# A change to a kernel

A Trainium2 kernel in Tile. Each change is traced through the code before it is run; then its result is given, and at the end why.

## The inputs

From the reference program:

~~~python
kernel_name = 'mk_adj_seq_d2_adj_512_4fa527'
~~~

The reference program's inputs, by name, type and shape:

~~~text
x: float32 [2708, 512]
adj: int32 [2708, 2708]
L0_gnn_Wq: float32 [512, 512]
L0_gnn_bq: float32 [512]
L0_gnn_Wk: float32 [512, 512]
L0_gnn_bk: float32 [512]
L0_gnn_Wv: float32 [512, 512]
L0_gnn_bv: float32 [512]
L0_gnn_Wo: float32 [512, 512]
L0_gnn_bo: float32 [512]
L0_gnn_W1: float32 [2048, 512]
L0_gnn_b1: float32 [2048]
L0_gnn_W2: float32 [512, 2048]
L0_gnn_b2: float32 [512]
L0_gnn_ln1_g: float32 [512]
L0_gnn_ln1_b: float32 [512]
L0_gnn_ln2_g: float32 [512]
L0_gnn_ln2_b: float32 [512]
L1_gnn_Wq: float32 [512, 512]
L1_gnn_bq: float32 [512]
L1_gnn_Wk: float32 [512, 512]
L1_gnn_bk: float32 [512]
L1_gnn_Wv: float32 [512, 512]
L1_gnn_bv: float32 [512]
L1_gnn_Wo: float32 [512, 512]
L1_gnn_bo: float32 [512]
L1_gnn_W1: float32 [2048, 512]
L1_gnn_b1: float32 [2048]
L1_gnn_W2: float32 [512, 2048]
L1_gnn_b2: float32 [512]
L1_gnn_ln1_g: float32 [512]
L1_gnn_ln1_b: float32 [512]
L1_gnn_ln2_g: float32 [512]
L1_gnn_ln2_b: float32 [512]
~~~

## The kernel

This version passes the check below. Parts that the changes do not touch are left out, as marked.

~~~python
from contextlib import ExitStack
import concourse.bass as bass
import concourse.tile as tile
from concourse import mybir
from concourse.masks import make_identity
from concourse._compat import with_exitstack
F32 = mybir.dt.float32
I32 = mybir.dt.int32
U16 = mybir.dt.uint16
BF16 = mybir.dt.bfloat16
AF = mybir.ActivationFunctionType
ALU = mybir.AluOpType
AX = mybir.AxisListType
PSUM = bass.MemoryType.PSUM
DRAM = bass.MemoryType.DRAM
P = 128
DM = 512
NH = 8
DK = DM // NH
FF = 2048
NC = DM // P
NP = NH // 2
NFC = FF // P
TB = 512
KB = 512
EPS = 1e-5
NEG = -1.0e9
LOWEST = -3.0e38
SAFE = 60.0
LIST = 24
SEG = 247
CAPS = (22, 14, 13, 12, 12, 11, 11, 10, 10, 9, 9, 9, 9, 8, 8, 8, 7, 7, 7, 6, 5, 3)
SLOTS = 2
# ... lines 34 to 40 stand in the diff
OWN = 11
EARLY = 3
PACE = (0.62, 0.72)
@with_exitstack
def by_rows(ctx: ExitStack, tc: tile.TileContext, x, xT, adj, layers, out):
    nc = tc.nc
    N = x.shape[0]
    NT = (N + P - 1) // P
    NKB = (N + KB - 1) // KB
    blocks = [(b, min(TB, N - b)) for b in range(0, N, TB)]
    const = ctx.enter_context(tc.tile_pool(name="const", bufs=1))
    big = ctx.enter_context(tc.tile_pool(name="big", bufs=1))
    dram = ctx.enter_context(tc.tile_pool(name="dram", bufs=1, space=DRAM))
    ident = const.tile([P, P], F32, name="ident")
    make_identity(nc, ident)
    mhalf = const.tile([P, 1], F32, name="mhalf")
    nc.gpsimd.memset(mhalf, -0.5)
    qT_d = dram.tile([DM, N], F32, name="qT_d")
    cT_d = dram.tile([DM, N], F32, name="cT_d")
    x1_d = dram.tile([N, DM], F32, name="x1_d")
    x1T_d = dram.tile([DM, N], F32, name="x1T_d")
    def chunked(ap):
        return ap.rearrange("(c p) n -> p c n", p=P)
# ... lines 64 to 67 left out
    def project(w, srcT):
        kT = big.tile([P, NP, N], F32, tag="kT", name="kT")
        v = big.tile([P, NT, DM], F32, tag="v", name="v")
        with tc.tile_pool(name="pw", bufs=1) as pw, tc.tile_pool(
            name="px", bufs=3
        ) as px, tc.tile_pool(name="pp", bufs=4, space=PSUM) as pp:
            xs = {}
            def load(i):
                b, bw = blocks[i]
# ... lines 77 to 80 left out
            for n in ("Wk", "Wq", "Wv"):
                wt[n] = pw.tile([P, NC, DM], F32, tag=n, name=n)
                nc.sync.dma_start(out=wt[n], in_=chunked(w[n]))
            bk = pw.tile([P, NC], F32, name="bk")
            nc.sync.dma_start(out=bk, in_=w["bk"])
            bq = pw.tile([P, NC], F32, name="bq")
            nc.sync.dma_start(out=bq, in_=w["bq"])
            bv = spread(pw, w["bv"], "bv")
            for i, (b, bw) in enumerate(blocks):
                if i + 1 < len(blocks):
                    load(i + 1)
                xg = xs.pop(i)
                for m in range(NC):
                    ps = pp.tile([P, TB], F32, tag="ps", name="ps")
                    for c in range(NC):
                        nc.tensor.matmul(
                            ps[:, :bw],
                            wt["Wk"][:, c, m * P : (m + 1) * P],
# ... lines 99 to 102 left out
                    nc.scalar.activation(
                        kT[:, m, b : b + bw], ps[:, :bw], AF.Identity, bias=bk[:, m : m + 1]
                    )
                qs = px.tile([P, NC, TB], F32, tag="qs", name="qs", bufs=2)
                for m in range(NC):
                    ps = pp.tile([P, TB], F32, tag="ps", name="ps")
                    for c in range(NC):
                        nc.tensor.matmul(
                            ps[:, :bw],
                            wt["Wq"][:, c, m * P : (m + 1) * P],
# ... lines 113 to 116 left out
                    nc.vector.tensor_scalar(
                        qs[:, m, :bw], ps[:, :bw], bq[:, m : m + 1], DK**-0.5, ALU.add, ALU.mult
                    )
                nc.gpsimd.dma_start(out=chunked(qT_d)[:, :, b : b + bw], in_=qs[:, :, :bw])
                for t0 in range(0, bw, P):
                    r = min(P, bw - t0)
                    ps = pp.tile([P, TB], F32, tag="ps", name="ps")
                    for c in range(NC):
                        nc.tensor.matmul(
                            ps[:r, :DM],
                            xg[:, c, t0 : t0 + r],
                            wt["Wv"][:, c, :],
# ... lines 129 to 133 left out
    def attend(kT, v):
        with tc.tile_pool(name="aq", bufs=2) as aq, tc.tile_pool(
            name="am", bufs=2
        ) as am, tc.tile_pool(name="asc", bufs=4) as asc, tc.tile_pool(
            name="apt", bufs=6
        ) as apt, tc.tile_pool(name="asm", bufs=4) as asm, tc.tile_pool(
            name="ps_s", bufs=2, space=PSUM
        ) as ps_s, tc.tile_pool(name="ps_t", bufs=2, space=PSUM) as ps_t, tc.tile_pool(
            name="ps_c", bufs=2, space=PSUM
        ) as ps_c:
# ... lines 144 to 158 left out
            def scores(t, j):
                r = min(P, N - t * P)
                qt, mk = ready[t]
                s = [asc.tile([P, NT * P], F32, tag="s", name="s") for _ in range(2)]
# ... lines 163 to 165 left out
                for c in range(NKB):
                    k0, kw = c * KB, min(KB, N - c * KB)
                    ps = ps_s.tile([P, 2, KB], F32, tag="ps", name="ps")
                    for a in range(2):
                        hd = slice(a * DK, (a + 1) * DK)
# ... lines 171 to 177 left out
                    for a in range(2):
                        nc.vector.tensor_tensor_reduce(
# ... lines 180 to 182 left out
                            scale=1.0,
# ... lines 184 to 201 left out
                rb = asm.tile([P, 2, DK], F32, tag="rb", name="rb")
                nc.vector.tensor_copy(rb[:r], ri[:r].unsqueeze(2).to_broadcast([r, 2, DK]))
                return s, rb
            def weigh(t, j, s, rb, ct):
# ... lines 206 to 208 left out
                def flip(g):
                    pts = []
                    n = min(4, NT - g)
                    for a in range(2):
# ... lines 213 to 224 left out
                        pts.append(pt)
                    return g, n, pts
                def add(g, n, pts):
                    for i in range(n):
                        kt = g + i
                        kw = min(P, N - kt * P)
                        for a in range(2):
                            h = 2 * j + a
                            nc.tensor.matmul(
                                cp[a * DK : (a + 1) * DK, :r],
                                v[:kw, kt, h * DK : (h + 1) * DK],
# ... lines 236 to 247 left out
                for g in range(0, NT, 4):
                    now = flip(g)
                    if before is not None:
                        add(*before)
                    before = now
# ... lines 253 to 256 left out
            def finish(t, j, s, rb, ct):
                weigh(t, j, s, rb, ct)
                if j == NP - 1:
                    q0, r = t * P, min(P, N - t * P)
                    nc.gpsimd.dma_start(out=chunked(cT_d)[:, :, q0 : q0 + r], in_=ct[:, :, :r])
            prepare(0)
            pending = None
            for t in range(NT):
                ct = aq.tile([P, NP, P], F32, tag="ct", name="ct")
                for j in range(NP):
                    sr = scores(t, j)
                    if pending is not None:
                        finish(*pending)
# ... lines 270 to 272 left out
            finish(*pending)
    def feed_forward(w, src, dst, dstT):
        w1 = big.tile([P, NC, FF], F32, tag="kT", name="w1")
        w2 = big.tile([P, NFC, DM], F32, tag="v", name="w2")
        with tc.tile_pool(name="fw", bufs=1) as fw, tc.tile_pool(
            name="fx", bufs=2
        ) as fx, tc.tile_pool(name="fh", bufs=NFC) as fh, tc.tile_pool(
            name="fs", bufs=4
        ) as fs, tc.tile_pool(name="ps_o", bufs=2, space=PSUM) as ps_o, tc.tile_pool(
            name="ps_t", bufs=2, space=PSUM
        ) as ps_t, tc.tile_pool(name="ps_f", bufs=3, space=PSUM) as ps_f:
# ... lines 284 to 288 left out
            b1 = fw.tile([P, NFC], F32, name="b1")
            nc.sync.dma_start(out=b1, in_=w["b1"])
            inputs = {}
            def load(i):
                b, bw = blocks[i]
# ... lines 294 to 296 left out
                for t0 in range(0, bw, P):
# ... lines 298 to 301 left out
                    xs.append(xt)
                inputs[i] = (cg, xs)
            load(0)
            for f in range(0, FF, DM):
                nc.sync.dma_start(out=w1[:, :, f : f + DM], in_=chunked(w["W1"])[:, :, f : f + DM])
            for f in range(0, NFC, 4):
                nc.sync.dma_start(
                    out=w2[:, f : f + 4, :], in_=chunked(w["W2"])[:, f : f + 4, :]
# ... lines 310 to 327 left out
            def flip(z, r, to, t0):
# ... lines 329 to 331 left out
                nc.scalar.copy(to[:, :, t0 : t0 + r], tp[:, :, :r])
            def after_attention(i):
                b, bw = blocks[i]
                cg, xs = inputs.pop(i)
                hs = []
                for n, t0 in enumerate(range(0, bw, P)):
# ... lines 338 to 350 left out
                    hs.append(h)
                return hs
            def turn(i, hs):
                b, bw = blocks[i]
                hT = fx.tile([P, NC, TB], F32, tag="hT", name="hT")
                for n, t0 in enumerate(range(0, bw, P)):
# ... lines 357 to 360 left out
            def hidden(i, hT):
                b, bw = blocks[i]
                fts = []
                for f in range(NFC):
                    ps = ps_f.tile([P, TB], F32, tag="pf", name="pf")
                    for c in range(NC):
                        nc.tensor.matmul(
                            ps[:, :bw],
                            w1[:, c, f * P : (f + 1) * P],
# ... lines 370 to 374 left out
                    nc.scalar.activation(ft[:, :bw], ps[:, :bw], AF.Relu, bias=b1[:, f : f + 1])
                    fts.append(ft)
                return fts
            def finish(i, hs, fts):
                b, bw = blocks[i]
                oT = None
                if dstT is not None:
                    oT = fx.tile([P, NC, TB], F32, tag="cg", name="oT")
                for n, t0 in enumerate(range(0, bw, P)):
                    r = min(P, bw - t0)
                    ps = ps_o.tile([P, DM], F32, tag="po", name="po")
                    for f in range(NFC):
                        nc.tensor.matmul(
                            ps[:r],
                            fts[f][:, t0 : t0 + r],
                            w2[:, f, :],
                            start=(f == 0),
                            stop=(f == NFC - 1),
                        )
                    z = fs.tile([P, DM], F32, tag="z", name="z", bufs=3)
                    nc.vector.tensor_tensor(z[:r], ps[:r], hs[n][:r], ALU.add)
                    norm(z, r, g2, e2)
                    nc.gpsimd.dma_start(out=dst[b + t0 : b + t0 + r, :], in_=z[:r])
                    if oT is not None:
                        flip(z, r, oT, t0)
                if oT is not None:
                    nc.gpsimd.dma_start(out=chunked(dstT)[:, :, b : b + bw], in_=oT[:, :, :bw])
            hs = after_attention(0)
            hT = turn(0, hs)
            for i in range(len(blocks)):
                more = i + 1 < len(blocks)
# ... lines 406 to 409 left out
                if more:
                    hT = turn(i + 1, hs_next)
                finish(i, hs, fts)
                if more:
                    hs = hs_next
    for n, w in enumerate(layers):
        last = n == len(layers) - 1
        kT, v = project(w, xT if n == 0 else x1T_d)
        attend(kT, v)
        feed_forward(w, x if n == 0 else x1_d, out if last else x1_d, None if last else x1T_d)
@with_exitstack
def by_edges(ctx: ExitStack, tc: tile.TileContext, x, xT, adj, layers, out, good):
    nc = tc.nc
    N = x.shape[0]
    NT = (N + P - 1) // P
    LW = N - (NT - 1) * P
    NL = len(layers)
# ... lines 427 to 434 left out
    dram = ctx.enter_context(tc.tile_pool(name="dram", bufs=1, space=DRAM))
    wts = ctx.enter_context(tc.tile_pool(name="wts", bufs=1))
    rows = ctx.enter_context(tc.tile_pool(name="rows", bufs=1))
    small = ctx.enter_context(tc.tile_pool(name="small", bufs=4))
    dn = ctx.enter_context(tc.tile_pool(name="dn", bufs=2))
# ... lines 440 to 442 left out
    own = {}
    at = None
# ... lines 445 to 458 left out
    zT_d = [None] + [dram.tile([NT, P, NC, P], F32, name=f"zT_d{n}") for n in range(1, NL)]
# ... lines 460 to 463 left out
    def matrix(w, name, tag):
        src = chunked(w[name])
        t = wts.tile([P, src.shape[1], src.shape[2]], F32, tag=tag, name=tag)
        k = max(1, src.shape[1] // 4)
        for c in range(0, src.shape[1], k):
            nc.sync.dma_start(out=t[:, c : c + k, :], in_=src[:, c : c + k, :])
        return t
# ... lines 471 to 474 left out
    def given_column(w, name):
        t = small.tile([P, NC], F32, tag=name, name=name, bufs=1)
        nc.sync.dma_start(out=t, in_=w[name])
        return t
    def turned_row(col, name, scale):
        t = rows.tile([P, DM], F32, tag=name, name=name)
        dg = dn.tile([P, NC, P], F32, tag="row", name="dg", bufs=3)
        for c in range(NC):
            nc.vector.tensor_scalar(
                dg[:, c, :], ident, col[:, c : c + 1], scale, ALU.mult, ALU.mult
            )
        yield t
        pr = ps.tile([P, DM], F32, tag="g", name="pr")
        for c in range(NC):
            nc.tensor.matmul(pr[:, c * P : (c + 1) * P], ones, dg[:, c, :], start=True, stop=True)
        nc.vector.tensor_copy(t, pr)
# ... lines 491 to 495 left out
    def finish(steps):
        for _ in steps:
            pass
    def column(w, name):
        t = small.tile([P, NC], F32, tag=name, name=name, bufs=1)
# ... lines 501 to 504 left out
    def lists_of(pa):
# ... lines 506 to 558 left out
        def kept():
            t, tops = full.pop(0)
            nc.gpsimd.tensor_copy(eighth[: size(t), t, :], tops[: size(t), :, 7])
        def lists(t):
            q0, r = t * P, size(t)
            aj = pa.tile([P, N], I32, tag="aj", name="aj")
            if len(full) > 1:
                kept()
# ... lines 567 to 573 left out
            for k, (m, mw) in enumerate(parts):
                nc.vector.max(out=tops[:r, k, :], in_=code[:r, m : m + mw])
            full.append((t, tops))
# ... lines 577 to 588 left out
        def counted():
            while full:
                kept()
# ... lines 592 to 627 left out
            while step < LIST:
                nxt = pa.tile([P, LIST], F32, tag=f"run{k}", name=f"run{k}", bufs=1)
                nc.vector.tensor_copy(nxt[:, :step], run[:, :step])
                nc.vector.tensor_tensor(
                    nxt[:, step:], run[:, step:], run[:, : LIST - step], ALU.add
                )
                run, step, k = nxt, 2 * step, k + 1
# ... lines 635 to 642 left out
        def ranked(hot, before, half):
            at = pa.tile([P, NT], F32, tag="at", name="at", bufs=1)
            for h in range(2):
# ... lines 646 to 668 left out
                nc.vector.tensor_reduce(at[:, ts], hot[:, ts, :], AX.X, ALU.add)
            ranks = pa.tile([P, NT], I32, tag="ranks", name="ranks", bufs=1)
            nc.vector.tensor_copy(ranks, at)
            moved = []
            for t in range(NT):
# ... lines 674 to 680 left out
                    oob_is_err=False,
                )
                tc.declare_no_dep(move.ins, group="moved", reason="no two tokens have one rank")
                tc.add_to_no_dep_group("moved", move.ins)
                moved.append(move)
            back = nc.gpsimd.dma_start(
                out=new[:, : NT - 1, :],
                in_=rec_d[: (NT - 1) * P, :].rearrange("(g p) c -> p g c", p=P),
            )
            rest = nc.gpsimd.dma_start(out=new[:LW, NT - 1, :], in_=rec_d[(NT - 1) * P :, :])
            for load in (back, rest):
                for move in moved:
                    tc.add_manual_dep(
                        load.ins,
                        move.ins.name,
                        mybir.DependencyInfo(
                            mybir.DependencyClass.Sync, mybir.DependencyReason.DATA
                        ),
                        reason="every list is in its place",
                    )
            nc.gpsimd.tensor_copy(ident_i, new[:, :, LIST])
        def listed():
# ... lines 703 to 709 stand in the diff
            b = i % XBS * XB
            bw = min(XB, N - b)
            t = wts.tile([P, NC, XB], F32, tag=f"w1_{5 + i % 3}", name="xg")
            nc.sync.dma_start(out=t[:, :, :bw], in_=chunked(xT)[:, :, b : b + bw])
            xg.append(t)
        def tokens(t, again):
            i, c0 = t * P // XB, t * P % XB
            if c0 == 0 and len(xg) < 2 * XBS:
                load()
            xs = xg[i + again * XBS]
            return lambda c: xs[:, c, c0 : c0 + size(t)]
        cols = given_column(w, "bq"), given_column(w, "bk")
        load()
        wk = matrix(w, "Wk", "wk")
        turning = turned_row(cols[1], "bk", 1.0)
        bk = next(turning)
        finish(turning)
        wv = matrix(w, "Wv", "wv")
        pa = tc.tile_pool(name="pa", bufs=2)
        lists, counted, ranked, listed = lists_of(pa.__enter__())
        done, before = 0, None
        for t in range(NT):
            r = size(t)
            xs = tokens(t, 0)
            kv = wts.tile([P, 2 * DM], F32, tag=f"w2_{5 + t % 3}", name="kvs")
            k = project(xs, r, wk, "k")
            nc.vector.tensor_tensor(kv[:r, :DM], k[:r], bk[:r], ALU.add)
            v = project(xs, r, wv, "v")
            nc.scalar.copy(kv[:r, DM:], v[:r])
            if before:
                nc.scalar.dma_start(**before)
            before = dict(out=kv_d[0][t * P : t * P + r, :], in_=kv[:r])
            if t == 0:
                load()
            while done < min(NT, 1 + LEAD * t):
                lists(done)
# ... lines 746 to 751 stand in the diff
                wq = matrix(w, "Wq", "wq")
                turning = turned_row(cols[0], "bq", DK**-0.5)
                bq = next(turning)
                finish(turning)
        nc.scalar.dma_start(**before)
        return bq, wq, listed, pa, tokens
    def first_queries(bq, wq, listed, pa, tokens, meanwhile):
        nonlocal at
        xrs = [own_rows(g) for g in blocks[0]]
        made = []
        def written():
            t, qs = made.pop(0)
            if t + 2 < NT:
                out = q_d[0][t * P : (t + 2) * P, :].rearrange("(two p) c -> p two c", p=P)
                nc.sync.dma_start(out=out, in_=qs)
                return
            for i in range(2):
                r = size(t + i)
                nc.sync.dma_start(out=q_d[0][(t + i) * P : (t + i) * P + r, :], in_=qs[:r, i])
        for t in range(NT):
            r = size(t)
            q = project(tokens(t, 1), r, wq, "q")
            if t % 2 == 0:
                qs = wts.tile([P, 2, DM], F32, tag=f"w2_{5 + t // 2 % 3}", name="qs")
                made.append((t, qs))
            nc.vector.scalar_tensor_tensor(
                qs[:r, t % 2], q[:r], DK**-0.5, bq[:r], ALU.mult, ALU.add
            )
            if len(made) > 2:
                written()
            if t == OWN - 1:
# ... lines 783 to 794 stand in the diff
            written()
    def own_rows(g):
        r = size(g)
        xr = dn.tile([P, DM], F32, tag="row", name="xr", bufs=3)
        gather(xr[:r], x, ident_i[:r, g : g + 1])
        return xr
    def turned_own(g, xr):
# ... lines 802 to 816 stand in the diff
        longer, most, least = sc[:, :NT], sc[:, NT : NT + 1], sc[:, NT + 1 : NT + 3]
        nc.vector.memset(least, 0.0)
        for g in range(NT):
            nc.gpsimd.tensor_copy(longer[:, g : g + 1], minus[:, g, CAPS[g] : CAPS[g] + 1])
        nc.vector.tensor_reduce(most, longer, AX.X, ALU.max)
        nc.vector.tensor_scalar(flags[:, 1:2], most, 0.0, None, ALU.is_lt)
        nc.vector.tensor_reduce(least[:, 0:1], minus[:, : NT - 1, 0], AX.X, ALU.min)
        nc.vector.tensor_copy(least[:LW, 1:2], minus[:LW, NT - 1, 0:1])
        nc.vector.tensor_scalar(flags[:, 2:4], least, 0.0, None, ALU.is_equal)
    def fetch(n, to, table, g):
        r = size(g)
        if n == 0:
            gather(to[:r], table, ident_i[:r, g : g + 1])
        else:
            nc.sync.dma_start(out=to[:r], in_=table[g * P : g * P + r, :])
    def gather(to, table, s):
        nc.gpsimd.indirect_dma_start(
            out=to,
            out_offset=None,
            in_=table[:, :],
            in_offset=bass.IndirectOffsetOnAxis(ap=s, axis=0),
            bounds_check=N - 1,
            oob_is_err=False,
        )
    def asked(n, g):
        r = size(g)
        if g in own:
            return own.pop(g)
        q = at.tile([P, DM], F32, tag="q", name="q", bufs=QB)
        if n == 0 and g not in blocks[1]:
            gather(q[:r], q_d[0], ident_i[:r, g : g + 1])
        else:
            table = q_own if n == 0 else q_d[n]
            nc.sync.dma_start(out=q[:r], in_=table[g * P : g * P + r, :])
        return q
# ... lines 852 to 856 left out
    class Tile:
        def __init__(self, g, q):
            self.g, self.r, self.q = g, size(g), q
            self.sc = at.tile([P, LIST, NH], F32, tag="sc", name="sc", bufs=2)
            self.p = at.tile([P, LIST, NH], F32, tag="p", name="p", bufs=2)
            self.acc = None
        def weights(self, kv, s0, c):
            r = self.r
            nc.vector.tensor_tensor(
                kv[:r, :c, :DM],
                kv[:r, :c, :DM],
# ... lines 868 to 870 left out
            nc.vector.tensor_reduce(
                self.sc[:r, s0 : s0 + c, :],
                kv[:r, :c, :DM].rearrange("p s (h d) -> p s h d", d=DK),
# ... lines 874 to 876 left out
        def weigh(self, kv, s0, c):
            r, g, p = self.r, self.g, self.p
            if s0 == 0:
                self.acc = at.tile([P, SLOTS, DM], F32, tag="acc", name="acc", bufs=2)
# ... lines 881 to 885 left out
            to = self.acc[:r] if s0 == 0 else kv[:r, :, DM:]
            for i in range(1, c):
                for h in range(NH):
                    hd = slice(h * DK, (h + 1) * DK)
                    nc.scalar.activation(
                        to[:, i, hd],
                        kv[:r, i, DM + h * DK : DM + (h + 1) * DK],
                        AF.Copy,
                        scale=p[:r, s0 + i, h : h + 1],
                    )
            nc.vector.tensor_tensor(
                to[:, 0, :].rearrange("p (h d) -> p h d", d=DK),
                kv[:r, 0, DM:].rearrange("p (h d) -> p h d", d=DK),
                p[:r, s0, :].unsqueeze(2).to_broadcast([r, NH, DK]),
                ALU.mult,
            )
            if s0:
                nc.vector.tensor_tensor(
                    self.acc[:r, :c, :], self.acc[:r, :c, :], kv[:r, :c, DM:], ALU.add
                )
        def sums(self, peak):
            r, g, S, acc, wide = self.r, self.g, CAPS[self.g], self.acc, self.wide
            while wide > 1:
# ... lines 909 to 920 left out
            su = small.tile([P, NH], F32, tag="su", name="su")
# ... lines 922 to 926 left out
        def divided(self):
            r = self.r
            cx = at.tile([P, DM], F32, tag="cx", name="cx", bufs=CXB)
            for h in range(NH):
                hd = slice(h * DK, (h + 1) * DK)
                nc.scalar.activation(
                    cx[:r, hd], self.acc[:r, 0, hd], AF.Copy, scale=self.su[:r, h : h + 1]
                )
            return cx
    def loads(n):
        ready = []
        for g, s0, c in (chunk for g in order for chunk in chunks_of(g)):
            r = size(g)
            kv = at.tile([P, SLOTS, 2 * DM], F32, tag="kv", name="kv", bufs=KVB)
            for s in range(s0, s0 + c):
                gather(kv[:r, s - s0, :], kv_d[n], idx[:r, g, s : s + 1])
            ready.append(kv)
            if len(ready) > EARLY:
                yield ready.pop(0)
        yield from ready
    def norm(z, r, gain, shift):
        st = small.tile([P, 6], F32, tag="st", name="st")
        nc.vector.bn_stats(st[:r], z[:r])
        mv = small.tile([P, 2], F32, tag="mv", name="mv")
        nc.vector.bn_aggr(mv[:r], st[:r])
        va = small.tile([P, 1], F32, tag="va", name="va")
        nc.vector.tensor_scalar(va[:r], mv[:r, 1:2], EPS, None, ALU.add)
        rd = small.tile([P, 1], F32, tag="rd", name="rd")
# ... lines 955 to 957 left out
        )
        nc.vector.scalar_tensor_tensor(z[:r], z[:r], rd[:r], shift[:r], ALU.mult, ALU.add)
    def flip(z, r, to, shift=None):
        tp = ps.tile([P, NC, P], F32, tag="g", name="tp")
        for c in range(NC):
            nc.tensor.transpose(tp[:, c, :r], z[:r, c * P : (c + 1) * P], ident[:r, :r])
        if shift is None:
            nc.scalar.copy(to, tp[:, :, :r])
            return
        for c in range(NC):
            nc.scalar.activation(
                to[:, c, :], tp[:, c, :r], AF.Identity, bias=shift[:, c : c + 1]
            )
    class Layer:
        def __init__(self, n, w):
            self.n, self.w, self.w1, self.w2, self.due = n, w, [], [], None
        def load_first(self):
            w = self.w
            self.wo = matrix(w, "Wo", "wo")
            self.bv = column(w, "bv")
            if self.n == 0:
                self.bo = row(w, "bo")
# ... lines 980 to 986 stand in the diff
            nc.sync.dma_start(
                out=t, in_=chunked(self.w["W1"])[:, :, 2 * P * j : 2 * P * (j + 1)]
            )
            self.w1.append(t)
        def load_w2(self, j):
            t = wts.tile([P, 2, DM], F32, tag=f"w2_{j}", name="w2")
            nc.sync.dma_start(out=t, in_=chunked(self.w["W2"])[:, 2 * j : 2 * j + 2, :])
            self.w2.append(t)
        def load_second(self, temp):
            w = self.w
            def sum_of(one, tag, other):
                t, u = row(w, one, tag), temp()
                nc.sync.dma_start(out=u, in_=other.to_broadcast([P, DM]))
                nc.vector.tensor_tensor(t, t, u, ALU.add)
                return t
            self.e1b2 = sum_of("ln1_b", "e1b2", w["b2"])
            self.g2 = row(w, "ln2_g")
            if self.n == NL - 1:
                self.e2 = row(w, "ln2_b", "e2")
            else:
                self.e2 = sum_of("ln2_b", "e2", layers[self.n + 1]["bo"])
        def load_next(self):
            nxt = layers[self.n + 1]
# ... lines 1010 to 1017 stand in the diff
            for i, g in enumerate(tiles):
# ... lines 1019 to 1030 stand in the diff
            r = size(g)
            q = project(lambda c: zT[:, c, :r], r, self.wq, "q")
            qs = dn.tile([P, DM], F32, tag="row", name="qs", bufs=3)
            nc.vector.scalar_tensor_tensor(
                qs[:r], q[:r], DK**-0.5, self.bq[:r], ALU.mult, ALU.add
            )
            self.kept()
            self.due = (g, qs)
        def kept(self):
            if self.due:
                g, qs = self.due
                r = size(g)
                nc.sync.dma_start(out=q_d[self.n][g * P : g * P + r, :], in_=qs[:r])
            self.due = None
        def attended(self, block, got):
            cTs, hs = [], []
            for g in block:
                r = size(g)
                cx = got.pop(g)
                cT = dn.tile([P, NC, P], F32, tag="cT", name="cT", bufs=3)
                flip(cx, r, cT[:, :, :r], self.bv)
                xb = dn.tile([P, DM], F32, tag="row", name="xb", bufs=3)
                fetch(self.n, xb, x if self.n == 0 else xb_d[self.n], g)
                cTs.append((g, r, cT, xb))
            yield
            for g, r, cT, xb in cTs:
                o = project(lambda c: cT[:, c, :r], r, self.wo, "o")
                h = dn.tile([P, DM], F32, tag="h", name="h", bufs=4)
# ... lines 1059 to 1062 left out
                hs.append(h)
                yield
            yield hs
        def turned(self, block, hs):
            hT = dn.tile([P, NC, 2 * P], F32, tag="hT", name="hT", bufs=1)
            c0 = 0
            for g, h in zip(block, hs):
# ... lines 1070 to 1073 left out
        def feed_forward(self, block, hs, hT):
            w = sum(size(g) for g in block)
            accs = [ps_a.tile([P, DM], F32, tag=f"a{i}", name=f"a{i}") for i in range(len(block))]
            fts = []
            def second(f):
                c0 = 0
                for g, a in zip(block, accs):
                    r = size(g)
                    nc.tensor.matmul(
                        a[:r],
                        fts[f][:, c0 : c0 + r],
                        self.w2[f // 2][:, f % 2, :],
                        start=(f == 0),
                        stop=(f == NFC - 1),
                    )
                    c0 += r
            for f in range(NFC):
                pf = ps_f.tile([P, 2 * P], F32, tag="f", name="pf")
                for c in range(NC):
                    nc.tensor.matmul(
                        pf[:, :w],
                        self.w1[f // 2][:, c, f % 2 * P : f % 2 * P + P],
# ... lines 1096 to 1099 left out
                ft = dn.tile([P, 2 * P], F32, tag="ft", name="ft", bufs=4)
                nc.scalar.activation(ft[:, :w], pf[:, :w], AF.Relu, bias=self.b1[:, f : f + 1])
                fts.append(ft)
                if f > 1:
                    second(f - 2)
                yield None
            second(NFC - 2)
            second(NFC - 1)
            zs = []
            for g, a, h in zip(block, accs, hs):
# ... lines 1110 to 1122 left out
                zs.append(z)
            yield zs
        def keys_values(self, block, zs):
            n = self.n + 1
            kvs = at.tile([P, SLOTS, 2 * DM], F32, tag="kv", name="kvs", bufs=KVB)
            zTs = []
            for g, z in zip(block, zs):
                r = size(g)
                zT = dn.tile([P, NC, P], F32, tag="cT", name="zT", bufs=3)
                if r < P:
                    nc.gpsimd.memset(zT, 0.0)
                flip(z, r, zT[:, :, :r], self.nbo)
                zTs.append(zT)
            yield
            for i, (g, z, zT) in enumerate(zip(block, zs, zTs)):
                r = size(g)
                kv = kvs[:, i, :]
                k = project(lambda c: zT[:, c, :r], r, self.kv[0], "k")
                nc.vector.tensor_tensor(kv[:r, :DM], k[:r], self.bk[:r], ALU.add)
                v = project(lambda c: zT[:, c, :r], r, self.kv[1], "v")
                nc.scalar.copy(kv[:r, DM:], v[:r])
                nc.sync.dma_start(out=zT_d[n][g], in_=zT)
                nc.sync.dma_start(out=xb_d[n][g * P : g * P + r, :], in_=z[:r])
                yield
            for i, g in enumerate(block):
# ... lines 1148 to 1151 left out
                    in_=kvs[:r, i, :],
                    in_offset=None,
                    bounds_check=N - 1,
                    oob_is_err=False,
                )
            yield
    now = Layer(0, layers[0])
    blocks = [(NT - 1, NT - 2)] + [
        (i, NT - 3 - i) for i in (*range(5, 8), *range(5), *range(8, NT // 2 - 1))
    ]
    NB = len(blocks)
    order = [g for block in blocks for g in block]
    def attend(n, got):
        peak = small.tile([P, NT], F32, tag="peak", name="peak", bufs=1)
        nc.vector.memset(peak, 0.0)
        loaded = loads(n)
        steps = [(g, s0, c, i) for g in order for i, (_, s0, c) in enumerate(chunks_of(g))]
        kv = next(loaded)
        yield 0.0
        q = asked(n, order[0])
        done = []
        for k in range(len(steps) + 3):
            if k < len(steps):
# ... lines 1175 to 1185 stand in the diff
                t1.weigh(kv, s0, c)
            if 1 < k <= len(steps) + 1 and done[k - 2][-1]:
                done[k - 2][0].sums(peak)
            if k > 2 and done[k - 3][-1]:
                t3 = done[k - 3][0]
                got[t3.g] = t3.divided()
            yield steps[k][2] / SLOTS if k < len(steps) else 0.5
        nc.vector.tensor_reduce(flags[:, 4 + n : 5 + n], peak, AX.X, ALU.max)
        nc.vector.tensor_scalar(
            flags[:, 4 + n : 5 + n], flags[:, 4 + n : 5 + n], SAFE, None, ALU.is_le
        )
    credit = 0.0
    def advance(more):
        nonlocal credit
        credit = min(credit + more, 1.5)
        while credit > 0 and len(got) < CXB - 1:
            cost = next(ahead, None)
            if cost is None:
                break
            credit -= cost
    def through(k):
        while blocks[k][-1] not in got:
            next(ahead)
# ... lines 1209 to 1221 stand in the diff
            through(0)
            early[0] = now.attended(blocks[0], got)
            next(early[0])
        if t == NT - 3:
            for _ in blocks[0]:
                next(early[0])
# ... lines 1228 to 1236 stand in the diff
    behind, pool = None, []
    for n in range(NL):
# ... lines 1239 to 1253 stand in the diff
            for _ in blocks[0]:
                next(early[n])
            finish(streamed)
        *_, hs = early[n]
        hT = now.turned(blocks[0], hs)
        turning = projecting = None
        for k, block in enumerate(blocks):
            more = k + 1 < NB
            asking = iter(())
            if n > 0 and k + AHEAD < NB:
                asking = now.queries(blocks[k + AHEAD])
            pace = 1.1 if k == 0 else PACE[n]
            for f, zs in enumerate(now.feed_forward(block, hs, hT)):
                if f == NFC:
                    break
                if f in (5, 6) and behind:
                    next(behind)
                    if f == 6:
                        for _ in behind:
                            advance(1.0)
                        behind = None
                if more and f == 10:
                    through(k + 1)
                    projecting = now.attended(blocks[k + 1], got)
                    next(projecting)
                if more and f == 11:
# ... lines 1280 to 1302 stand in the diff
                        if f > 2:
                            nxt.load_w2(f // 2 - 1)
                    if f == 6:
                        nxt.load_first()
                    if f in (7, 9):
                        pool += nxt.preloaded(blocks[f - 7] + blocks[f - 6])
            if not last:
                behind = now.keys_values(block, zs)
            if more:
                hs = hs_next
        finish(ahead)
        if last:
            checked()
        else:
            nxt.wq = now.wq
# ... lines 1318 to 1328 stand in the diff
    pr = ps.tile([P, DM], F32, tag="g", name="pr")
    nc.tensor.matmul(pr[:1, :1], ones[:, :1], held, start=True, stop=True)
    nc.vector.tensor_copy(good, pr[:1, :1])
def gnn_transformer(tc: tile.TileContext, x, xT, adj, layers, out):
    nc = tc.nc
    with tc.tile_pool(name="result", bufs=1) as result:
        good = result.tile([1, 1], F32, name="good")
        by_edges(tc, x, xT, adj, layers, out, good)
        redo = result.tile([1, 1], I32, name="redo")
        nc.vector.tensor_scalar(redo, good, P - 0.5, None, ALU.is_lt)
        again = nc.values_load(redo[0:1, 0:1], min_val=0, max_val=1)
        with tc.If(again > 0):
            by_rows(tc, x, xT, adj, layers, out)
_MATRICES = ("Wq", "Wk", "Wv", "Wo", "W1", "W2")
_COLUMNS = ("bq", "bk", "b1")
_ROWS = ("bv", "bo", "b2", "ln1_g", "ln1_b", "ln2_g", "ln2_b")
def kernel(**inputs):
    import numpy as _np
    import concourse.bacc as _bacc
    import concourse.tile as _tile
    from concourse import mybir as _mybir
    from concourse.bass_utils import run_bass_kernel_spmd as _run
# ... lines 1351 to 1359 left out
    layers = []
    for n in range(2):
        w = {}
        for k in _MATRICES:
            w[k] = given(f"in_{n}_{k}", _np.asarray(inputs[f"L{n}_gnn_{k}"]).T)
        for k in _COLUMNS:
            w[k] = given(f"in_{n}_{k}", _np.asarray(inputs[f"L{n}_gnn_{k}"]).reshape(-1, 128).T)
        for k in _ROWS:
            w[k] = given(f"in_{n}_{k}", _np.asarray(inputs[f"L{n}_gnn_{k}"]).reshape(1, -1))
        layers.append(w)
    out = nc.dram_tensor("out_0", x.shape, _mybir.dt.float32, kind="ExternalOutput").ap()
    with _tile.TileContext(nc) as tc:
        gnn_transformer(tc, xa, xTa, adj, layers, out)
    r = _run(nc, [arrays], core_ids=[0])
    return r.results[0]["out_0"]
~~~

## The check

Each version is built for the chip and then run in the instruction-level simulator with its race detector on. The run must end, and the outputs must be finite and agree with the reference within bounds. A version can fail by a data race, a semaphore race, a deadlock, NaN or inf, wrong values, a read of memory that it has not written, or a refusal by the build. The simulator fills memory that was never written with NaN and refuses most reads of bytes that still belong to an earlier tile. Tile gives a tile its slot at its first write; tiles of one tag take their slots in the order in which the code first writes them, while other ready work may be reordered; a deadlock over slots is found when the kernel is built.

## Change 1, to the kernel above

~~~diff
--- before.py
+++ after.py
@@ -34,7 +34,7 @@
 QB = 3
 KVB = 5
 CXB = 3
-AHEAD = 7
+AHEAD = 8
 XB, XBS = 256, 11
 LEAD = 1.3
 QT = 6
@@ -703,7 +703,7 @@
             nc.vector.tensor_scalar(idx, new[:, :, :LIST], 1.0, 1.0, ALU.max, ALU.subtract)
             nc.vector.tensor_scalar(minus, new[:, :, :LIST], 0.0, NEG, ALU.is_equal, ALU.mult)
         return lists, counted, ranked, listed
-    def first(w):
+    def first(w, meanwhile):
         xg = []
         def load():
             i = len(xg)
@@ -746,6 +746,7 @@
                 done += 1
                 if done == NT:
                     counts = counted()
+            meanwhile(t)
             if t == NT - 2:
                 ranked(*counts)
             if t == QT:
@@ -783,12 +784,16 @@
                 listed()
                 pa.__exit__(None, None, None)
                 at = ctx.enter_context(tc.tile_pool(name="at", bufs=2))
+                for g in blocks[0]:
+                    own[g] = at.tile([P, DM], F32, tag="q", name="q", bufs=QB)
+                to = dict(own)
                 next(ahead)
             if t in (OWN, OWN + 2):
                 k = (t - OWN) // 2
                 zTs = [turned_own(g, xr) for g, xr in zip(blocks[k], xrs)]
                 for g, xr, zT in zip(blocks[k], xrs, zTs):
-                    own_query(g, k, xr, zT, bq, wq)
+                    own_query(g, zT, to.get(g, xr), bq, wq)
+                    advance(0.5)
                 xrs = [own_rows(g) for g in blocks[1]] if k == 0 else []
             meanwhile(t)
         while made:
@@ -802,15 +807,12 @@
         zT = dn.tile([P, NC, P], F32, tag="cT", name="zT", bufs=3)
         flip(xr, size(g), zT[:, :, : size(g)])
         return zT
-    def own_query(g, k, xr, zT, bq, wq):
+    def own_query(g, zT, to, bq, wq):
         r = size(g)
         q = project(lambda c: zT[:, c, :r], r, wq, "q")
-        to = xr if k else at.tile([P, DM], F32, tag="q", name="q", bufs=QB)
         nc.vector.scalar_tensor_tensor(to[:r], q[:r], DK**-0.5, bq[:r], ALU.mult, ALU.add)
-        if k:
+        if g in blocks[1]:
             nc.sync.dma_start(out=q_own[g * P : g * P + r, :], in_=to[:r])
-        else:
-            own[g] = to
     def checked():
         sc = at.tile([P, LIST, NH], F32, tag="sc", name="checks", bufs=2)
         sc = sc.rearrange("p s h -> p (s h)")
@@ -980,7 +982,7 @@
             self.g1 = row(w, "ln1_g")
             self.nb2 = column(w, "b2")
             nc.vector.tensor_scalar(self.nb2, self.nb2, -1.0, None, ALU.mult)
-            self.b1 = small.tile([P, NFC], F32, tag="b1", name="b1", bufs=1)
+            self.b1 = small.tile([P, NFC], F32, tag="b1", name="b1", bufs=2)
             nc.sync.dma_start(out=self.b1, in_=w["b1"])
         def load_w1(self, j):
             t = wts.tile([P, NC, 2 * P], F32, tag=f"w1_{j}", name="w1")
@@ -1010,8 +1012,6 @@
             self.cols = given_column(nxt, "bq"), given_column(nxt, "bk")
             self.nbo = column(nxt, "bo")
             nc.vector.tensor_scalar(self.nbo, self.nbo, -1.0, None, ALU.mult)
-            self.kv = [matrix(nxt, k, k.lower()) for k in ("Wk", "Wv")]
-            self.wq = matrix(nxt, "Wq", "wq")
         def preloaded(self, tiles):
             both = at.tile([P, SLOTS, 2 * DM], F32, tag="kv", name="zTs", bufs=KVB)
             both = both.rearrange("p s (two c t) -> p (s two) c t", two=2, t=P)
@@ -1019,12 +1019,15 @@
                 nc.sync.dma_start(out=both[:, i], in_=zT_d[self.n][g])
             return [(g, both[:, i]) for i, g in enumerate(tiles)]
         def queries(self, tiles):
-            for i, g in enumerate(tiles):
-                zT = dn.tile([P, NC, P], F32, tag="cT", name="zT", bufs=3)
-                nc.sync.dma_start(out=zT, in_=zT_d[self.n][g])
+            zTs = []
+            for i in range(len(tiles) + 1):
+                while len(zTs) < min(i + 2, len(tiles)):
+                    zT = dn.tile([P, NC, P], F32, tag="cT", name="zT", bufs=3)
+                    nc.sync.dma_start(out=zT, in_=zT_d[self.n][tiles[len(zTs)]])
+                    zTs.append(zT)
                 yield
-                self.query(g, zT)
-                yield
+                if i < len(tiles):
+                    self.query(tiles[i], zTs[i])
             self.kept()
             yield
         def query(self, g, zT):
@@ -1175,11 +1178,11 @@
                 g, s0, c, i = steps[k]
                 if i == 0:
                     t = Tile(g, q)
-                    at_g = order.index(g)
-                    q = asked(n, order[at_g + 1]) if at_g + 1 < NT else None
                 if k > 0:
                     kv = next(loaded)
                 t.weights(kv, s0, c)
+                if i == 1 and g != order[-1]:
+                    q = asked(n, order[order.index(g) + 1])
                 done.append((t, kv, s0, c, i + 1 == len(chunks_of(g))))
             if 0 < k <= len(steps):
                 t1, kv, s0, c, _ = done[k - 1]
@@ -1209,13 +1212,15 @@
     got = {}
     ahead = attend(0, got)
     early = {}
-    def meanwhile(t):
-        if t == 1:
+    def beside_keys(t):
+        if t == NT - 10:
             now.load_first()
-        if t == 3:
+        if t == NT - 8:
             now.load_second(temp)
-        if t > 3 and len(now.w2) < 5:
-            (now.load_w2 if len(now.w2) < len(now.w1) else now.load_w1)(len(now.w2))
+        if t > NT - 8 and len(now.w2) < 5:
+            now.load_w1(len(now.w1))
+            now.load_w2(len(now.w2))
+    def beside_queries(t):
         if t > OWN:
             advance(1.0 if t < NT - 4 else 0.6)
         if t == NT - 4:
@@ -1228,9 +1233,9 @@
     def temp():
         return dn.tile([P, DM], F32, tag="h", name="temp", bufs=4)
     with tc.manual_schedule(engines={mybir.EngineType.Pool}):
-        made = first(layers[0])
+        made = first(layers[0], beside_keys)
         with tc.manual_schedule(engines={mybir.EngineType.DVE}):
-            first_queries(*made, meanwhile)
+            first_queries(*made, beside_queries)
     for j in range(len(now.w1), NFC // 2):
         now.load_w1(j)
         now.load_w2(j)
@@ -1239,15 +1244,17 @@
         last = n == NL - 1
         nxt = None if last else Layer(n + 1, layers[n + 1])
         if n > 0:
+            streamed = now.queries([g for block in blocks[4:AHEAD] for g in block])
+            next(streamed)
             while pool:
                 now.query(*pool.pop(0))
             got = {}
             ahead = attend(n, got)
             next(ahead)
-            now.kept()
             through(0)
-            streamed = now.queries([g for block in blocks[4:AHEAD] for g in block])
-            for _ in range(2 * (2 * (AHEAD - 4) - 2)):
+            now.load_second(temp)
+            now.load_w2(NFC // 2 - 1)
+            for _ in range(2 * (AHEAD - 4) - 2):
                 next(streamed)
             early[n] = now.attended(blocks[0], got)
             next(early[n])
@@ -1280,23 +1287,26 @@
                     for hs_next in projecting:
                         advance(0.5)
                 advance(pace)
-                if f in (0, 2, 4, 7, 9):
+                if f in (0, 3, 7, 9):
                     next(asking, None)
                 if more and f == NFC - 1:
                     finish(asking)
                     hT = now.turned(blocks[k + 1], hs_next)
-                if k == 0 and not last:
-                    if f == 1:
+                if not last:
+                    if (k, f) == (0, 10):
                         now.load_next()
-                    if f == 8:
-                        turning = [
-                            turned_row(now.cols[1], "bk", 1.0),
-                            turned_row(now.cols[0], "bq", DK**-0.5),
-                        ]
-                        now.bk, nxt.bq = [next(turn) for turn in turning]
-                    if f == 12:
-                        for turn in turning:
-                            finish(turn)
+                        now.kv = [matrix(nxt.w, "Wk", "wk")]
+                    if (k, f) == (0, 14):
+                        now.kv.append(matrix(nxt.w, "Wv", "wv"))
+                    if (k, f) == (3, 2):
+                        now.wq = matrix(nxt.w, "Wq", "wq")
+                    if f == 1 and k in (1, 3):
+                        i, name, scale = (1, "bk", 1.0) if k == 1 else (0, "bq", DK**-0.5)
+                        turning = turned_row(now.cols[i], name, scale)
+                        rows_of = now if k == 1 else nxt
+                        setattr(rows_of, name, next(turning))
+                    if f == 3 and k in (1, 3):
+                        finish(turning)
                 if not last and not more:
                     if f % 2:
                         nxt.load_w1(f // 2)
@@ -1318,11 +1328,10 @@
             for _ in range(2):
                 nxt.query(*pool.pop(0))
             nxt.kept()
-            own[order[0]] = asked(n + 1, order[0])
+            for g in order[:2]:
+                own[g] = asked(n + 1, g)
             finish(behind)
             behind = None
-            nxt.load_second(temp)
-            nxt.load_w2(NFC // 2 - 1)
             now = nxt
     held = small.tile([P, 1], F32, tag="held", name="held", bufs=1)
     nc.vector.tensor_reduce(held, flags, AX.X, ALU.min)
~~~

### Trace

1. Hunks in order.
 - `AHEAD` goes from 7 to 8.
 - `first` takes `meanwhile` and calls it for each t.
 - `first_queries` makes both `own` tiles (tag "q", 3 slots) at t = OWN-1, keeps a copy `to`, and calls `advance(0.5)` after each `own_query`.
 - `own_query` loses k and the tile allocation.
 - "b1" gets 2 slots.
 - `load_next` loses three matrix loads.
 - `queries` prefetches into "cT" (3 slots) and yields once per tile.
 - `attend` asks for the next q at i == 1.
 - The weight loads move into `beside_keys`.
 - The layer-1 opening is reordered, and `load_second` and the last `load_w2` move there.
 - The Wk, Wv, Wq loads and the bk, bq rows are staged over k = 0, 1 and 3.
 - Two q tiles are preasked at the end of layer 0.

2. Sizes. `CAPS` has 22 entries and XB*XBS = 2816, so NT = 22. The blocks are (21,20), (5,14), (6,13), (7,12), (0,19), (1,18), (2,17), (3,16), (4,15), (8,11), (9,10), so NB = 11. The smallest cap is 3 and SLOTS is 2. The body of `chunks_of` is left out; with chunks of at most two slots, every tile has at least two chunks.

3. Does asking at i == 1 ever leave a stale q? With two or more chunks per tile, i == 1 occurs for each one. It comes before the next tile's `Tile(g, q)`. `g != order[-1]` skips only the last, where nothing follows.

4. Is an own q read before it is written? At t = 11, `own_query(21)` writes `to[21]`, then `advance(0.5)` runs step 0. That step does `asked(0, 21)`, which is `own.pop`, on written bytes. Its cost of 1.0 leaves credit -0.5.
 `own_query(20)` follows, and its advance brings credit to 0, so no step runs. At t = 12, `advance(1.0)` runs step 1, which pops own[20], already written, and then step 2. The copy `to` survives the pops.

5. Is `q_own` read before it is written? Tile 20 has chunks 2, 2, 1, at steps 2 to 4, so tile 5 is asked at step 3. At t = 13 `own_query(5)` stores its row; the advance brings credit from -0.5 to 0 and no step runs. `own_query(14)` stores its row; the next advance reaches 0.5 and runs step 3. Both rows are written by then, and `to.get(g, xr)` falls back to xr for them.

6. Is `q_d[0]` gathered early? Tile 6 is asked at i == 1 of tile 14. Tile 5 has six chunks (steps 5 to 10), so tile 14 starts at step 11 and the ask is step 12. `len(got) < CXB - 1` stops `advance` after step 7, until tiles 21 and 20 are taken at t = 18. After that the credit (cap 1.5, then 0.6 per t) reaches about step 10 by t = 21. `while made: written()` finishes the table first.

7. Do the manually ordered queues cycle here? Under manual order DVE sees q(21), the step 0 weights, q(20). Step 0 needs four kv gathers, issued on Pool by `next(ahead)` at t = 10, and the already written q. Nothing in it waits for q(20). The `own_rows(blocks[1])` gathers need "row" slots, freed when `turned_own` has read the first pair. The three q slots take 21, 20, 5, and tile 14, asked at step 6, reuses 21's slot. There is no cycle.

8. `beside_keys`: t = 12 runs `load_first` and t = 14 runs `load_second`. From t = 15 to 19, five pairs load into w1_0..4 and w2_0..4. `first` uses w1_5..7 and w2_5..7, so the tags are disjoint. The later loop starts at `len(now.w1)` = 5. The added b1 slot is 64 bytes; the full SBUF total cannot be formed from the printed lines.

9. Staged weights. `keys_values` for block 0 first runs at k = 1, f = 5. By then kv[0] is loaded at (0,10), kv[1] at (0,14), and nbo and cols by `load_next` at (0,10). bk is made at (1,1) and finished at (1,3). `nxt.bq` is finished at (3,3) and Wq loads at (3,2). Their first user, `nxt.query`, comes after the block loop, past `nxt.wq = now.wq`. Each name exists before it is read.

10. End of layer 0. The first two pool entries are 21 and 20. Both queries run, `nxt.kept()` stores the second, and only then do the two `asked` calls read `q_d[1]`. The layer-0 q tiles are done after `finish(ahead)`.

11. Opening of layer 1, with `now.kept()` removed. Six pool queries cover 5, 14, 6, 13, 7, 12, and each stores its predecessor, so only 12 is pending. `through(0)` runs to step 7 and asks only for 5 and 14. The first streamed query then stores 12. `load_second` and `load_w2(7)` come before `attended` and `feed_forward` use them.

12. Is "cT" overcommitted? With 8 tiles, one `next` and then 2*4-2 = 6 more leave the generator at i = 6. Queries 0 to 5 are done, and zT6 and zT7 are loaded but not consumed. `attended(blocks[0])` then writes cT for 21 and 20, making four live tiles for three slots, and queries 6 and 7 are written later in the code. This could be a slot deadlock.

13. Testing that: cT21 takes the third slot. cT20 can take any freed slot. The projection `o` of tile 21 reads only cT21 and Wo; it does not need cT20, so it can run while cT20 waits. Its completion frees cT21's slot and cT20 proceeds. Projection 20 follows, then queries 6 and 7.
 This needs the transposed tile 20 to sit in PSUM while `o` gets another PSUM tile. The slot count of `ps` is left out. Neither DVE nor Pool is manually ordered here, so other ready work may pass. In "row", qs5 (due), xb21 and xb20 fill three slots; qs6 can take the slot of xb21, freed once h21 is done, which does not depend on qs6. So this suspicion narrows to one stall that resolves itself.

14. In-loop `asking`: two zT loads at f = 0, query at f = 3, query at f = 7, `kept` at f = 9. Both cT slots are free before `attended` at f = 10. k = 0, 1, 2 cover blocks 8, 9, 10; the streamed eight cover blocks 4 to 7, and the pool covers 0 to 3. Every query row is written well before it is asked for.

15. Weighing: no certain fault appears. The riskiest new access is the write of cT20 with zT6 and zT7 outstanding. It is closed by `project(lambda c: cT[:, c, :r], r, self.wo, "o")`, which for tile 21 releases a slot without needing tile 20. What doubt remains is a deadlock there. The forecast is a pass.

Verdict before the run: it passes the check (chance of passing: 77 in 100).

### Result

The version passed the check.

## Why change 1 passed

A near version produced NaN or inf:

~~~text
NonfiniteError: q_own_105 has 65536 nan elements, 100%
~~~

From that version to this one:

~~~diff
--- before.py
+++ after.py
@@ -1179,9 +1179,9 @@
                 if i == 0:
                     t = Tile(g, q)
-                    at_g = order.index(g)
-                    q = asked(n, order[at_g + 1]) if at_g + 1 < NT else None
                 if k > 0:
                     kv = next(loaded)
                 t.weights(kv, s0, c)
+                if i == 1 and g != order[-1]:
+                    q = asked(n, order[order.index(g) + 1])
                 done.append((t, kv, s0, c, i + 1 == len(chunks_of(g))))
             if 0 < k <= len(steps):
~~~

The weakest place is the first read of `q_own`. The added `advance(0.5)` starts attention at t = 11: step 0 runs there, and steps 1 and 2 run in `advance(1.0)` at t = 12. The rows of tiles 5 and 14 are stored only at t = 13, by `nc.sync.dma_start(out=q_own[g * P : g * P + r, :], in_=to[:r])`.

Step 2 is the first chunk of tile 20. The near version asked for the next query under `if i == 0:`, so `asked(0, 5)` was issued at t = 12, ahead of any store. Its message, 65536 NaN elements, equals 128 × 512, one full tile of `q_own`.

Here the ask sits under `if i == 1 and g != order[-1]:`, which makes it step 3. Credit is -0.5 after t = 12, reaches 0 after `own_query(5)`, and reaches 0.5 only after `own_query(14)`. Step 3 therefore comes after both stores in program order, and the read of tile 5's rows depends on the store of those rows.

The older kernel also asked at i == 0. It had no `advance(0.5)`, so step 2 fell in `meanwhile(t)` at t = 13, after both stores.

The deciding rule is in the code and the message: a read that precedes its write in program order gets no dependency on it. The chunk split 2, 1 and 2, 2, 1 is likely, as `chunks_of` is left out.

On a chip. No chip run of this version is shown, and a pass in the simulator leaves that open.

The trace in hindsight. The forecast was right. Step 5 decided it: it placed the ask for tile 5 at step 3 and followed the credit to a point after both stores, which is exactly what the near version lacked. No step that bears on the result is found false. Step 7 is loose in saying that step 0 needs four kv gathers: with `EARLY = 3` the first `next(loaded)` issues the gathers of four kv tiles, and step 0 reads only the first of those tiles. Step 1 is loose in saying that `queries` yields once per tile: it yields twice more than it has tiles, as steps 12 and 14 count it. The pass settles, for the build and the simulator, the cT and PSUM doubt of steps 12 and 13 and the SBUF total left open in step 8. Steps 2 to 7 and 11 rested on the unprinted `chunks_of`, and step 13 on an unprinted PSUM slot count.

To carry over. When work paced by a credit is started earlier, recount which step first reads a DRAM table and whether its store comes earlier in program order; moving a prefetch by one chunk can decide it.
